# A change to a kernel

A Trainium2 kernel in raw Bass. Each change is traced through the code before it is run; then its result is given, and at the end why.

## The inputs

From the reference program:

~~~python
kernel_name = 'mk_prb_d1_jaxref_r4_78d7f6'
_drawn_inputs = setup_inputs
def setup_inputs(seed: int=0):
    np.random.seed(seed)
    _w = jnp.asarray
    def _L0_attn_setup():
        import jax, jax.numpy as jnp
        import numpy as np
        D_MODEL = 256
        D_STATE = 16
        D_CONV = 4
        EXPAND = 2
        D_INNER = D_MODEL * EXPAND
        B_SZ = 2
        SEQ = 1024
        key = jax.random.key(seed)
        ks = jax.random.split(key, 11)
        rn = lambda i, shape, scale=1.0: jax.random.normal(ks[i], shape, jnp.float32) * scale
        return {'x': rn(0, (B_SZ, SEQ, D_MODEL)), 'W_in': rn(1, (D_MODEL, D_INNER), D_MODEL ** (-0.5)), 'b_in': rn(2, (D_INNER,), 0.01), 'conv_w': rn(3, (D_INNER, 1, D_CONV), 0.1), 'conv_b': rn(4, (D_INNER,), 0.01), 'A': rn(5, (D_STATE, D_STATE), 0.1), 'Bp': rn(6, (D_STATE,)), 'Cp': rn(7, (D_STATE,)), 'Dp': rn(8, (1,)), 'W_out': rn(9, (D_INNER, D_MODEL), D_INNER ** (-0.5)), 'b_out': rn(10, (D_MODEL,), 0.01)}
    _L0_attn_in = _L0_attn_setup()
    def _L0_ffn_setup():
        import jax, jax.numpy as jnp
        import numpy as np
        NUM_HEADS = 16
        TOP_K = 2
        key = jax.random.key(seed)
        ks = jax.random.split(key, 5)
        B, S, D, E = (4, 512, 256, 8)
        scale = 0.02
        return {'x': jax.random.normal(ks[0], (B, S, D), dtype=jnp.float32), 'W_qkv': jax.random.normal(ks[1], (D, 3 * D), dtype=jnp.float32) * scale, 'b_qkv': jnp.zeros((3 * D,), dtype=jnp.float32), 'W_gate': jax.random.normal(ks[2], (D, E), dtype=jnp.float32) * scale, 'b_gate': jnp.zeros((E,), dtype=jnp.float32), 'W_experts': jax.random.normal(ks[3], (E, D, D), dtype=jnp.float32) * scale, 'b_experts': jnp.zeros((E, D), dtype=jnp.float32)}
    _L0_ffn_in = _L0_ffn_setup()
    _d = {'L0_attn_x': _L0_attn_in['x'], 'L0_attn_W_in': _L0_attn_in['W_in'], 'L0_attn_b_in': _L0_attn_in['b_in'], 'L0_attn_conv_w': _L0_attn_in['conv_w'], 'L0_attn_conv_b': _L0_attn_in['conv_b'], 'L0_attn_A': _L0_attn_in['A'], 'L0_attn_Bp': _L0_attn_in['Bp'], 'L0_attn_Cp': _L0_attn_in['Cp'], 'L0_attn_Dp': _L0_attn_in['Dp'], 'L0_attn_W_out': _L0_attn_in['W_out'], 'L0_attn_b_out': _L0_attn_in['b_out'], 'L0_ffn_W_qkv': _L0_ffn_in['W_qkv'], 'L0_ffn_b_qkv': _L0_ffn_in['b_qkv'], 'L0_ffn_W_gate': _L0_ffn_in['W_gate'], 'L0_ffn_b_gate': _L0_ffn_in['b_gate'], 'L0_ffn_W_experts': _L0_ffn_in['W_experts'], 'L0_ffn_b_experts': _L0_ffn_in['b_experts']}
    _x0 = _d['L0_attn_x']
    _d['L0_attn_x'] = jax.random.normal(jax.random.fold_in(jax.random.key(seed), 1), (8, 512, 256), dtype=_x0.dtype)
    del _x0
    return _d
def setup_inputs(seed=0):
    import zlib
    import numpy as np
    out = dict(_drawn_inputs(seed))
    spreads = {'L0_ffn_b_qkv': (0.0, 0.1),
     'L0_ffn_b_gate': (0.0, 0.273),
     'L0_ffn_b_experts': (0.0, 0.361)}
    factors = {'L0_attn_b_in': 8.0, 'L0_attn_b_out': 6.082, 'L0_ffn_W_qkv': 4.433}
    for name, (base, spread) in spreads.items():
        noise = np.random.default_rng([zlib.crc32(name.encode()), seed]).standard_normal(out[name].shape)
        drawn = base * np.exp(spread * noise) if base else spread * noise
        out[name] = jnp.asarray(drawn.astype(out[name].dtype))
    for name, factor in factors.items():
        out[name] = (out[name] * factor).astype(out[name].dtype)
    return out
~~~

## The kernel

This version passes the check below. Parts that the changes do not touch are left out, as marked.

~~~python
from collections import namedtuple
from contextlib import ExitStack
import concourse.bass as bass
from concourse import mybir
F32 = mybir.dt.float32
F32R = mybir.dt.float32r
ALU = mybir.AluOpType
ACT = mybir.ActivationFunctionType
AX = mybir.AxisListType
NB = 8
NG = 4 * NB
STEPS = 8 * NG
LAG = 11
END = STEPS + LAG + 5
NP = 3
NM = 4
W_QK, W_VG, W_E0, W_E1, W_IN, W_OUT, W_E2, W_E3 = range(8)
W_E = (W_E0, W_E1, W_E2, W_E3)
Unit = namedtuple("Unit", "kind b i t read bank use frees item before")
COST = {"T": 0.45, "V": 0.75, "Q": 1.42, "Z": 2.05, "Y": 1.42, "C": 0.45, "M": 1.42, "O": 1.5, "G": 2.8, "B": 0.55,
        "X": 0.15, "P": 0.45}
WANTED = {("T", i): -30 for i in range(2)}
WANTED.update({("V", i): -30 for i in range(4)})
WANTED.update({("Z", i): -20 for i in range(2)})
WANTED.update({("Q", i): -30 for i in range(4)})
WANTED.update({("Y", i): 4 * i - 8 for i in range(4)})
WANTED.update({("M", i): 2 * i for i in range(16)})
WANTED.update({("O", i): i // 2 * 8 + 6 + i % 2 * 2 for i in range(4)})
WANTED.update({("C", 0): -12, ("G", 0): -10, ("B", 0): -10, ("B", 1): -10, ("B", 2): -10, ("B", 3): -10})
def plan():
    steps = {t: [] for t in range(-2, END + 1)}
    at, xh, ln = {}, {0: -1}, {0: -1, 1: 2}
    steps[-1] = [(k, 0, i) for k, i in (("T", 0), ("T", 1), ("Q", 0), ("Q", 1), ("V", 0), ("V", 1), ("V", 2), ("V", 3))]
    for u in steps[-1]:
        at[u] = -1
    todo = [(k, b, i) for b in range(NB) for k, i in WANTED if b == 0 or k not in "GB"]
    todo = sorted((u for u in todo if u not in at), key=lambda u: 32 * u[1] + WANTED[u[0], u[2]])
    def after(key, k):
        return at[key] + k if key in at else END
    def soonest(kind, b, i):
        if kind == "T":
            return max([ln.get(b, END) + 5, 7] + [after(("M", b - 2, n), 1) for n in range(16) if b >= 2])
        if kind == "V":
            return max(after(("T", b, 1), 1), 32 * b - 18 if b > 1 else 0)
        if kind == "Q":
            return max(after(("T", b, 1), 1), 32 * b - 10 if i < 2 else 32 * b + 6 if b else 1)
        if kind == "G":
            return 2
        if kind == "B":
            return after(("G", 0, 0), 3)
        if kind == "Z":
            return max(xh[b] + 3, 4) if b in xh else END
        if kind == "Y":
            t = after(("Z", b, 1), 1) if i == 0 else after(("Y", b, i - 1), 4)
            return max(t, after(("B", 0, 3), 1)) if b == 0 else t
        if kind in "CM":
            return after(("V", b, 3), 8 if kind == "M" else 9)
        return max(after(("Y", b, i // 2 * 2 + 1), 9), after(("C", b, 0), 1))
    def fixed(t):
        pairs = (0 <= t < STEPS) + (LAG <= t < STEPS + LAG)
        return 0.45 * pairs + 1.05 * (LAG + 2 <= t < STEPS + LAG + 2 and (t - LAG) % 2 == 0)
    last, spent = STEPS + LAG - 3, 0.0
    for t in range(END):
        row = steps[t]
        left = sum(COST[u[0]] for u in todo) + sum(fixed(n) + (COST["X"] + COST["P"]) / 8 for n in range(t, last))
        spent = min(spent, 0.0) + left / max(last - t, 1) - fixed(t)
        g, rest = divmod(t - 8, 8)
        if rest == 0 and 0 <= g < NG:
            row.append(("X", g // 4, g))
            spent -= COST["X"]
        g, rest = divmod(t - LAG - 9, 8)
        if rest == 0 and 0 <= g < NG:
            row.append(("P", g // 4, g))
            spent -= COST["P"]
        while spent > 0:
            k = next((k for k, u in enumerate(todo) if soonest(*u) <= t), None)
            if k is None:
                break
            u = todo.pop(k)
            for u in [u, ("Z", u[1], 1)] if u[0] == "Z" else [u]:
                row.append(u)
                at[u] = t
                spent -= COST[u[0]]
            if u[0] == "Z":
                todo.remove(u)
            if u[0] == "Y" and u[2] == 3:
                xh[u[1] + 1] = max(ln[u[1] + 1] + 5, t + 1)
                ln[u[1] + 2] = max(32 * u[1] + 64 - 29, xh[u[1] + 1] + 1)
    assert not todo, todo
    for b in range(NB):
        assert max(at["Q", b, 0], at["Q", b, 1]) < 32 * b - 5 + 5 * (b == 0)
        assert max(at["Q", b, 2], at["Q", b, 3]) < 32 * b + 11
        assert b == 0 or at["C", b - 1, 0] < at["V", b, 3] + 6
        assert b < 2 or at["M", b - 2, 15] < at["V", b, 3] + 6
        assert b == 0 or xh[b - 1] + 3 < ln[b] + 5 and at["T", b - 1, 1] < ln[b] + 3
    units, n, item, uses, frees, held = {}, 0, 0, [0] * 3, [0] * 3, [None] * 3
    used, free = [-9] * 3, [-9] * 3
    for t, row in steps.items():
        units[t] = []
        for k, (kind, b, i) in enumerate(row):
# ... lines 101 to 110 left out
            item += 2 * (kind in "MO")
            held[bank] = u
            units[t].append(u)
    return units, xh, ln
AT, XH, LN = plan()
UNIT = {(u.kind, u.b, u.i): u for units in AT.values() for u in units}
KRYLOV = {("T", 1): (6, 7), ("Q", 0): (8,)}
GATE = [("m", "DVE", 0), ("s", "POOL", 0), ("e", "ACT", 1), ("z", "DVE", 2), ("r", "DVE", 2), ("g", "POOL", 2),
        ("x0", "DVE", 3), ("q0", "DVE", 3), ("w0", "POOL", 3), ("y0", "DVE", 4), ("k0", "DVE", 4), ("d", "DVE", 4),
        ("x1", "DVE", 4), ("q1", "DVE", 4), ("w1", "POOL", 4), ("y1", "DVE", 5), ("k1", "DVE", 5), ("t", "POOL", 5),
        ("c", "POOL", 5), ("h0", "POOL", 5), ("h1", "POOL", 5), ("l", "DVE", 6)]
ON = {name: on for name, on, _ in GATE}
def gate_at(t, engine):
    for b in range(NB):
        for name, on, late in GATE:
            if on == engine and UNIT["V", b, 3].t + 1 + late == t:
                yield b, name
def early(t):
    return AT[t - 1][-1:] if t - 1 in AT else []
def late(t):
    return AT[t][:-1] if t in AT else []
def store_at(b):
    return max(UNIT["P", b, 4 * b + 3].read + 1, UNIT["M", b, 15].read + 2, UNIT["O", b, 3].read + 2)
def gate_count(b, name):
    mine = [n for n, on, _ in GATE if on == ON[name]]
    return b * len(mine) + mine.index(name) + 1
def y_read(t):
    return [(u.b, u.i) for u in early(t) + late(t) if u.kind == "Y"]
def program(nc, x, wqk, bqk, wvg, bv, bg, win, bin_, cw, cwt, cb, A, AT_, Bp, Cp, Dp, wout, bout, wexp, bexp, out, kd, rd):
    ctx = ExitStack()
    with ctx:
        def sb(name, shape, dt=F32):
            return ctx.enter_context(nc.sbuf_tensor(name, shape, dt))
        def sem(name):
            return ctx.enter_context(nc.semaphore(name))
        def F(ap):
            return ap.bitcast(F32)
        PS = [ctx.enter_context(nc.psum_tensor(f"PS{i}", [128, 512], F32)) for i in range(4)]
        OB, FB = PS[0], PS[1:4]
        SB = ctx.enter_context(nc.psum_tensor("SB", [128, 2, 512], F32))
        TB = ctx.enter_context(nc.psum_tensor("TB", [128, 2, 512], F32))
        qst = sb("qst", [128, 3, 2, 512], F32R)
        kst = sb("kst", [128, 3, 2, 512], F32R)
        Pt = sb("Pt", [128, NP, 2, 512])
        uc = sb("uc", [128, 2, 512])
        with ExitStack() as start:
            raw2 = start.enter_context(nc.sbuf_tensor("raw2", [128, 2, 512], F32))
            raw3 = start.enter_context(nc.sbuf_tensor("raw3", [128, 2, 512], F32))
            tiny = start.enter_context(nc.sbuf_tensor("tiny", [128, 4, 512], F32))
            kprow = start.enter_context(nc.sbuf_tensor("kprow", [1, 768], F32))
            halves = start.enter_context(nc.sbuf_tensor("halves", [128, 2, 256], F32R))
# ... lines 162 to 167 left out
        qkh = sb("qkh", [128, 2, 512], F32R)
        qkl = sb("qkl", [128, 2, 512], F32R)
# ... lines 170 to 182 left out
        V = sb("V", [128, 2, 4, 16, 17])
# ... lines 184 to 187 left out
        ys = sb("ys", [128, 2, 512])
# ... lines 189 to 210 left out
        G = sb("G", [128, 6, 4, 8])
# ... lines 212 to 224 left out
        kp = kprow[0:1, :]
        Rraw = ys[:, :, :].rearrange("p a c -> p (a c)")[:, 0:640]
# ... lines 227 to 232 left out
        s_c = [sem(f"const_in{i}") for i in range(8)]
        s_x0 = [sem(f"x0_in{i}") for i in range(4)]
        s_x = [sem(f"x_in{i}") for i in range(3)]
        s_st = [sem(f"stack_in{i}") for i in range(3)]
        s_st0 = sem("first_stack_in")
        s_mr = [sem(f"max_rows_in{i}") for i in range(3)]
        s_kd, s_rd, s_rr = sem("kd_out"), sem("rd_out"), sem("rraw_in")
        s_bt, s_srs = sem("bias_rows_in"), sem("step_rows_in")
        s_br, s_be = sem("bias_raw_in"), sem("be_in")
        s_out = sem("stored")
        s_S, s_ST, s_PV = sem("S_done"), sem("ST_done"), sem("PV_done")
        s_full = [sem(f"bank_full{i}") for i in range(3)]
        s_kx, s_kr = sem("krylov_mm"), sem("response_mm")
# ... lines 246 to 248 left out
        s_xTh, s_V, s_qkh, s_zh = sem("xT_hi"), sem("V_copied"), sem("qk_hi"), sem("z_hi")
        s_th, s_yh, s_xh, s_mc = sem("tanh_done"), sem("y_hi"), sem("x_hi"), sem("mt_filled")
# ... lines 251 to 255 left out
        s_cv, s_y, s_rc = sem("conv_taps"), sem("y_done"), sem("recip_done")
        s_kv, s_kp, s_Rl = sem("krylov_copied"), sem("kernel_row"), sem("R_lo")
# ... lines 258 to 261 left out
        s_gate = {"DVE": sem("gate_vector"), "POOL": sem("gate_pool"), "ACT": sem("gate_scalar")}
        def kp_rows(w):
            return w.rearrange("(k p) n -> p k n", p=128)
# ... lines 265 to 280 left out
        C_A, C_AT, C_BP, C_CP, C_DP, C_BQ, C_BG, C_CW = range(8)
        def full(kind, b, i):
            u = UNIT[kind, b, i]
            return s_full[u.bank], u.use
        def freed(kind, b, i):
            u = UNIT[kind, b, i]
            return s_free[u.bank], u.frees
        def bank_read(u):
            return (s_mc, u.item + 2) if u.kind in "MO" else (s_free[u.bank], u.frees)
        def gate_done(b, name):
            return s_gate[ON[name]], gate_count(b, name)
        def stacked(g):
            return s_st[g % 3], 192 * (g // 3 + 1) - 96 * (g % 3 == 0)
        def max_rows(g):
            return s_mr[g % 3], 64 * (g // 3 + 1)
        def x_loaded(b):
            return s_x[b % 3], 16 * (b // 3 if b % 3 == 0 else b // 3 + 1)
        def half_stack(e, g, h, s):
            r, p = g % 3, 64 * (g % 2) + 32 * h
            b, half = g // 4, g % 4 // 2
            for i in (0, 1):
                e.wait_ge(*freed("Q", b, 2 * half + i))
            if g >= 3:
                e.wait_ge(s_ST, 8 * (g - 2))
            else:
                e.wait_ge(s_pad, 2 * g + 2)
            src = slice(p, p + 32)
            for k, (q_part, k_part) in enumerate(((qkh, qkh), (qkh, qkl), (qkl, qkh))):
                dst = slice(64 * h + 16 * k, 64 * h + 16 * k + 16)
                e.dma_start(F(qst[dst, r, :, :]), F(q_part[src, 0, :])).then_inc(s, 16)
                e.dma_start(F(kst[dst, r, :, :]), F(k_part[src, 1, :])).then_inc(s, 16)
        block = ctx.enter_context(nc.Block())
        @block.tensor
        def _(e):
            def three(P, pairs, start=True, stop=True):
                n, k, ins = 3 * len(pairs), 0, None
                for (lh, ll), (rh, rl) in pairs:
                    for u, v in ((lh, rh), (ll, rh), (lh, rl)):
                        ins = e.matmul(P, u, v, start=(start and k == 0), stop=(stop and k == n - 1))
                        k += 1
                return ins
            def unit(u):
# ... lines 323 to 341 left out
                elif u.kind == "V":
                    if i == 0:
                        e.wait_ge(*freed("T", b, 1))
                        if b == 0:
                            e.wait_ge(s_lo[W_VG], 1)
# ... lines 347 to 349 left out
                elif u.kind == "Q":
                    half, w = divmod(i, 2)
                    if i == 0:
                        e.wait_ge(*freed("T", b, 1))
                        if b == 0:
                            e.wait_ge(s_lo[W_QK], 1)
# ... lines 356 to 369 left out
                elif u.kind == "Y":
                    if i == 0:
                        e.wait_ge(*freed("Z", b, 1))
                        if b == 0:
                            e.wait_ge(s_lo[W_IN], 1)
                    ds = slice(128 * i, 128 * i + 128)
                    ins = three(P[:, :], [((winh[:, f, ds], winl[:, f, ds]), (zh[:, f, :], zl[:, f, :]))
# ... lines 377 to 388 left out
                elif u.kind == "O":
                    half, a2 = divmod(i, 2)
                    if a2 == 0:
                        e.wait_ge(s_yl, 4 * b + 2 * half + 2)
                        if half == 0:
                            e.wait_ge(*freed("C", b, 0))
                            if b == 0:
                                e.wait_ge(s_be, 48)
                                e.wait_ge(s_lo[W_OUT], 4)
                    for a in (2 * a2, 2 * a2 + 1):
                        o = P[:, 256 * (a % 2):256 * (a % 2) + 256]
# ... lines 400 to 405 left out
                elif u.kind == "G":
                    e.wait_ge(s_rr, 16)
                    e.wait_ge(s_pc, 2)
                    for c, (lo, n, r) in enumerate(((0, 512, 128), (128, 384, 128), (256, 256, 128), (384, 128, 128))):
# ... lines 410 to 416 left out
            def krylov(s):
                P = TB[:, s % 2, :]
                m = 1 << s
                pw, pt = Pm[:, s % 2, 0:16], Pm[:, s % 2, 16:32]
                if s == 0:
                    e.wait_ge(s_pm0, 2)
                    e.wait_ge(s_c[C_BP], 16)
                else:
                    e.wait_ge(s_kv, 2 * s)
                ins = e.matmul(P[0:16, 0:m], pt, V0[:, 0:m], start=True, stop=True)
                if s < 8:
                    e.matmul(P[0:16, 256:272], pt, pw, start=True, stop=True)
                    ins = e.matmul(P[0:16, 272:288], pw, pt, start=True, stop=True)
                ins.then_inc(s_kx, 1)
            def score(t):
                g, a, jj = t // 8, t % 8 // 2, t % 2
                if t:
                    e.wait_ge(s_mx, t)
                if t % 8 == 0:
                    e.wait_ge(*stacked(g))
                if t == 0:
                    e.wait_ge(s_st0, 96)
                for h in range(2):
                    rows = slice(64 * h, 64 * h + 48)
                    ins = e.matmul(SB[:, h, :], qst[rows, g % 3, jj, 128 * a:128 * a + 128], kst[rows, g % 3, jj, :],
                                   start=True, stop=True)
                ins.then_inc(s_S, 1)
            def turned(t):
# ... lines 445 to 447 left out
                else:
                    e.wait_ge(s_kp, 1)
                if t % 8 == 0:
                    e.wait_ge(*max_rows(g))
# ... lines 452 to 456 left out
            def values(m):
                g, a = m // 4, m % 4
                e.wait_ge(s_ex, 2 * m + 2)
                if a == 0:
                    if g:
                        e.wait_ge(s_ot, g)
                    else:
                        e.wait_ge(s_init, 1)
                        e.wait_ge(s_pc, 1)
                    if g % 4 == 0:
                        e.wait_ge(s_V, 4 * (g // 4) + 4)
                for j in range(4):
                    ins = e.matmul(OB[32 * j:32 * j + 17, :], V[:, g // 4 % 2, a, 4 * (g % 4) + j, :],
                                   Pt[:, (2 * m + j % 2) % NP, j // 2, :], start=(a == 0), stop=(a == 3))
                ins.then_inc(s_PV, 1)
            def idle_turns(n):
                for _ in range(n):
                    e.matmul(OB[:, 0:128], ident[:, :], ident[:, :], start=True, stop=True)
            e.wait_ge(s_id, 2)
            e.wait_ge(s_init, 1)
            idle_turns(5)
            for s in range(6):
                krylov(s)
                idle_turns(1)
            for t in range(-1, END):
                if 0 <= t < STEPS:
                    score(t)
                if LAG <= t < STEPS + LAG:
                    turned(t - LAG)
                m, odd = divmod(t - LAG - 2, 2)
                if odd == 0 and 0 <= m < STEPS // 2:
                    values(m)
                for u in AT[t]:
                    unit(u)
                    if t == -1:
                        for s in KRYLOV.get((u.kind, u.i), ()):
                            krylov(s)
                        if (u.kind, u.i) == ("Q", 1):
                            e.wait_ge(s_kv, 17)
                            e.wait_ge(s_c[C_CP], 16)
                            e.matmul(TB[0:1, 1, :], cpc[:, :], V0[:, :], start=True, stop=True).then_inc(s_kr, 1)
                if t == -1:
                    idle_turns(10)
        @block.scalar
        def _(e):
            def split(w):
                stg, src, hi, lo, sc = stages[w]
                e.wait_ge(s_w[w], 16)
                e.activation(hi, stg, ACT.Copy, scale=sc).then_inc(s_hi[w], 1)
            def mt_copy(item, P, scale=None):
                if item >= NM:
                    e.wait_ge(s_mt, item - NM + 1)
                if scale is None:
                    return e.copy(mt[:, item % NM, :], P)
                return e.activation(mt[:, item % NM, :], P, ACT.Copy, scale=scale)
            def unit(u):
                P, b, i = FB[u.bank], u.b, u.i
                if u.kind in "PG" or u.kind == "Z" and i == 0:
                    return
                e.wait_ge(s_full[u.bank], u.use)
                if u.kind == "X":
                    if i:
                        e.wait_ge(*max_rows(i - 1))
                    e.copy(mh[:, :], P[0:16, 0:128]).then_inc(s_mh, 1)
                elif u.kind == "T":
                    if b == 1 and i == 0:
                        e.wait_ge(s_lo[W_E2], 1)
                        e.wait_ge(s_lo[W_E3], 1)
                    e.copy(xTh[b % 2][:, i, :], P[:, :]).then_inc(s_xTh, 1)
                elif u.kind == "V":
                    if b >= 2 and i == 0:
                        e.wait_ge(s_PV, 16 * (b - 1))
                    e.copy(V[:, b % 2, i, :, 0:16], P[:, 0:256].rearrange("p (h d) -> p h d", h=16)).then_inc(s_V, 1)
                elif u.kind == "Q":
                    half, w = divmod(i, 2)
                    g = 4 * b + 2 * half
                    if w == 0:
                        if g:
                            e.wait_ge(*stacked(g - 1))
                            if g == 2:
                                e.wait_ge(s_st0, 96)
                        else:
                            e.wait_ge(s_c[C_BQ], 16)
                    m = 2 * w + half
                    e.activation(qkh[:, w, :], P[:, :], ACT.Identity, bias=bq[:, m:m + 1]).then_inc(s_qkh, 1)
                elif u.kind == "Z":
                    e.wait_ge(*full("Z", b, 0))
                    for f in range(2):
                        e.copy(zh[:, f, :], FB[UNIT["Z", b, f].bank][:, :]).then_inc(s_zh, 1)
                elif u.kind == "Y":
                    n = 4 * b + i
                    if n >= 2:
                        e.wait_ge(s_cv, 4 * n - 4)
                    else:
                        e.wait_ge(s_lo[W_OUT], 4)
                    e.copy(uc[:, i % 2, :], P[:, :]).then_inc(s_free[u.bank], 1)
                elif u.kind == "C":
                    if b:
                        e.wait_ge(*full("O", b - 1, 1))
                    e.copy(cT[:, :], P[0:72, :]).then_inc(s_free[u.bank], 1)
                elif u.kind == "M":
                    a, e2 = i % 4, i // 4
                    if i == 0:
                        e.wait_ge(*gate_done(b, "c"))
                    for k in range(2):
                        c = 2 * e2 + k
                        mt_copy(u.item + k, P[:, 256 * k:256 * k + 256], cpad[:, b % 2, a, c:c + 1]).then_inc(s_mc, 1)
                elif u.kind == "O":
                    for k in range(2):
                        mt_copy(u.item + k, P[:, 256 * k:256 * k + 256]).then_inc(s_mc, 1)
                elif u.kind == "B":
                    if i == 0:
                        e.wait_ge(s_lo[W_E0], 1)
                        e.wait_ge(s_lo[W_E1], 1)
                    e.copy(Bt[:, i, :], P[:, :]).then_inc(s_free[u.bank], 1)
            def tanh(b, d):
                n = 4 * b + d
                e.wait_ge(s_cv, 4 * n + 4)
                if n:
                    e.wait_ge(s_yl, n)
                else:
                    e.wait_ge(*full("B", 0, 3))
                e.activation(th[:, :], ys[:, d % 2, :], ACT.Tanh, scale=0.5).then_inc(s_th, 1)
            def y_hi(b, d):
                e.wait_ge(s_y, 4 * b + d + 1)
                if b:
                    e.wait_ge(*full("O", b - 1, d // 2 * 2 + 1))
                elif d == 0:
                    e.wait_ge(*full("B", 0, 3))
                e.copy(yh[:, d, :], th[:, :]).then_inc(s_yh, 1)
            def x_hi(b, a):
                e.wait_ge(s_xn, 4 * b + a + 1)
                if b and a == 0:
                    e.wait_ge(*full("Y", b - 1, 3))
                e.copy(xhn[:, a, :], xn[:, a, :]).then_inc(s_xh, 1)
            def krylov(s):
                P = TB[:, s % 2, :]
                m = 1 << s
                e.wait_ge(s_kx, s + 1)
                if s < 8:
                    e.copy(Pm[:, (s + 1) % 2, :], P[0:16, 256:288]).then_inc(s_kv, 1)
                e.copy(V0[:, m:2 * m], P[0:16, 0:m]).then_inc(s_kv, 1)
            def at_start(t):
                if t == 0:
                    split(W_E0)
                elif t == 2:
                    e.wait_ge(s_rr, 16)
                    e.copy(Rh[:, :], Rraw).then_inc(s_Rh, 1)
                elif t == 1:
                    split(W_E1)
# ... lines 607 to 617 left out
            for i in (C_A, C_AT, C_BP):
                e.dma_start(*small[i]).then_inc(s_c[i], 16)
            e.dma_start(stages[W_QK][0], kp_rows(wqk)).then_inc(s_w[W_QK], 16)
            for i in (C_CP, C_DP):
                e.dma_start(*small[i]).then_inc(s_c[i], 16)
            e.dma_start(stages[W_VG][0], kp_rows(wvg)).then_inc(s_w[W_VG], 16)
            e.wait_ge(s_c[C_A], 16)
            e.wait_ge(s_c[C_AT], 16)
            for k in range(2):
                e.activation(Pm[:, 0, 16 * k:16 * k + 16], am[:, k, :], ACT.Tanh).then_inc(s_pm0, 1)
            for s in range(6):
                krylov(s)
            split(W_QK)
            for t in range(-1, END + 1):
                for u in early(t):
                    unit(u)
                T = t - LAG
                if 0 <= T < STEPS:
# ... lines 636 to 638 left out
                    else:
                        e.wait_ge(s_lo[(W_QK, W_VG, W_IN)[T]], 1)
                    e.activation(Pt[:, T % NP, :, :], TB[:, :, :], ACT.Exp, scale=0.25).then_inc(s_ex, 1)
                g, rest = divmod(t - LAG - 8, 8)
# ... lines 643 to 650 left out
                for u in late(t):
                    unit(u)
                    if t == -1:
                        if (u.kind, u.i) == ("T", 1):
                            split(W_VG)
                        for s in KRYLOV.get((u.kind, u.i), ()):
                            krylov(s)
                        if (u.kind, u.i) == ("Q", 1):
                            e.wait_ge(s_kr, 1)
                            e.wait_ge(s_id, 3)
                            e.copy(kp[:, 256:768], TB[0:1, 1, :]).then_inc(s_kp, 1)
                            e.wait_ge(s_kp, 1)
                            e.wait_ge(s_c[C_DP], 16)
                            e.activation(kp[:, 256:257], kp[:, 256:257], ACT.Identity,
                                         bias=dpc[:, :]).then_inc(s_kp, 1)
                for b, d in y_read(t - 6):
                    y_hi(b, d)
                for b, d in y_read(t - 4):
                    tanh(b, d)
                for b in range(NB):
                    if 0 <= t - XH[b] < 4:
                        x_hi(b, t - XH[b])
# ... lines 673 to 677 left out
        def _(e):
            def split(w):
                stg, src, hi, lo, sc = stages[w]
                e.wait_ge(s_hi[w], 1)
                if w == W_OUT:
                    for a in range(4):
                        e.scalar_tensor_tensor(out=lo[:, a, :], in0=stg[:, a, :], scalar=sc, in1=F(hi)[:, a, :],
                                               op0=ALU.mult, op1=ALU.subtract).then_inc(s_lo[w], 1)
                else:
                    e.tensor_tensor(lo, stg, F(hi), ALU.subtract).then_inc(s_lo[w], 1)
            def conv(b, d, s):
                y, v, n = ys[:, d % 2, :], uc[:, d % 2, :], 4 * b + d
                if s == 0:
                    e.wait_ge(*freed("Y", b, d))
                    if n >= 2:
                        e.wait_ge(s_y, n - 1)
                    else:
                        e.wait_ge(*full("G", 0, 0))
                        e.wait_ge(s_Rl, 1)
                        if n == 0:
                            e.wait_ge(s_c[C_CW], 16)
                    if b == 0:
                        e.wait_ge(*freed("B", 0, d))
                    ins = e.scalar_tensor_tensor(out=y, in0=v, scalar=cwc[:, d, 3:4], in1=Bt[:, d, :],
                                                 op0=ALU.mult, op1=ALU.add)
                else:
                    e.wait_ge(s_cv, 4 * n + s)
                    ins = e.scalar_tensor_tensor(out=y[:, s:512], in0=v[:, 0:512 - s], scalar=cwc[:, d, 3 - s:4 - s],
                                                 in1=y[:, s:512], op0=ALU.mult, op1=ALU.add)
                ins.then_inc(s_cv, 1)
            def unit(u):
                P, b, i = FB[u.bank], u.b, u.i
                if u.kind == "X":
                    e.wait_ge(s_mh, i + 1)
                    ins = e.tensor_tensor(ml[:, :], P[0:16, 0:128], F(mh[:, :]), ALU.subtract)
                elif u.kind == "P":
                    return normalise(i)
                elif u.kind == "T":
                    e.wait_ge(s_xTh, 2 * b + i + 1)
                    ins = e.tensor_tensor(xTl[b % 2][:, i, :], P[:, :], F(xTh[b % 2][:, i, :]), ALU.subtract)
                elif u.kind == "V":
                    e.wait_ge(s_V, 4 * b + i + 1)
                    if i == 0:
                        if b:
                            e.wait_ge(*gate_done(b - 1, "c"))
                        else:
                            e.wait_ge(s_c[C_BG], 16)
                    ins = e.tensor_tensor(G[:, 0, i, :], P[:, 256:264], bgb[:, :], ALU.add)
                elif u.kind == "Q":
                    half, w = divmod(i, 2)
                    m = 2 * w + half
                    e.wait_ge(s_qkh, 4 * b + i + 1)
                    ins = e.scalar_tensor_tensor(out=qkl[:, w, :], in0=P[:, :], scalar=bq[:, m:m + 1],
                                                 in1=F(qkh[:, w, :]), op0=ALU.add, op1=ALU.subtract)
                elif u.kind == "Z" and i == 1:
                    for f in range(2):
                        v = UNIT["Z", b, f]
                        e.wait_ge(s_zh, 2 * b + f + 1)
                        e.tensor_tensor(zl[:, f, :], FB[v.bank][:, :], F(zh[:, f, :]),
                                        ALU.subtract).then_inc(s_free[v.bank], 1)
                    return
                elif u.kind == "G":
                    e.wait_ge(s_full[u.bank], u.use)
                    e.wait_ge(s_init, 6)
                    ins = e.tensor_copy(srow[:, 3:515], P[0:1, :])
                else:
                    return
                ins.then_inc(s_free[u.bank], 1)
            def normalise(g):
# ... lines 747 to 749 left out
                if g:
                    e.wait_ge(*freed("P", (g - 1) // 4, g - 1))
                e.reciprocal(rc[:, :].unsqueeze(2), O4[:, :, 16:17]).then_inc(s_rc, 1)
                e.wait_ge(s_rc, g + 1)
# ... lines 754 to 759 left out
                def bc(v):
                    return v.unsqueeze(2).to_broadcast([128, 4, 8])
                def after(*names):
                    for k in names:
                        e.wait_ge(*gate_done(b, k))
# ... lines 765 to 819 left out
            def at_start(t):
# ... lines 821 to 825 left out
                elif t == 2:
                    e.wait_ge(s_Rh, 1)
                    e.tensor_tensor(Rl[:, :], Rraw, F(Rh[:, :]), ALU.subtract).then_inc(s_Rl, 1)
                elif t == 4:
                    split(W_IN)
# ... lines 831 to 835 left out
            def largest(t):
                g, a, jj = t // 8, t % 8 // 2, t % 2
                e.wait_ge(s_S, t + 1)
                if t % 8 == 0 and g >= 2:
                    e.wait_ge(*full("X", (g - 2) // 4, g - 2))
                e.tensor_reduce(mx[:, g % 2, 0:2, 4 * jj + a], SB[:, :, :], AX.X, ALU.max).then_inc(s_mx, 1)
            e.memset(OB[:, :], 0.0).then_inc(s_init, 1)
            e.memset(F(cst[:, :, :]), 0.0).then_inc(s_init, 1)
# ... lines 844 to 848 left out
            for k in range(9):
                layer_norm(0, k)
            split(W_QK)
            for t in range(-1, END + 1):
                if 0 <= t < STEPS:
                    largest(t)
                for s in range(4):
                    for b, d in y_read(t - s - 1):
                        conv(b, d, s)
                for u in early(t):
                    unit(u)
                for u in late(t):
                    unit(u)
# ... lines 862 to 878 left out
        def _(e):
            last = {}
            def acc_settled(b, a):
                if (b, a) in last:
                    e.wait_ge(*last[b, a])
                else:
                    e.wait_ge(s_xn, 4 * b + a + 1)
            def grow(item, b, a):
                e.wait_ge(s_mc, item + 1)
                acc_settled(b, a)
                v = acc[:, b % 3, a, :]
                e.tensor_tensor(v, v, mt[:, item % NM, :], ALU.add).then_inc(s_mt, 1)
                last[b, a] = s_mt, item + 1
            def add_attention(g):
                b, c = g // 4, 64 * (g % 4)
                v = acc[:, b % 3, :, c:c + 64]
                e.wait_ge(*freed("P", b, g))
                for a in range(4):
                    acc_settled(b, a)
                e.tensor_tensor(v, v, at[:, :].rearrange("p (a c) -> p a c", a=4), ALU.add).then_inc(s_ad, 1)
                for a in range(4):
                    last[b, a] = s_ad, g + 1
            def gate(b, name):
                def bc(v):
                    return v.unsqueeze(2).to_broadcast([128, 4, 8])
# ... lines 904 to 932 left out
            def split(w):
                stg, src, hi, lo, sc = stages[w]
                e.wait_ge(s_hi[w], 1)
                e.tensor_tensor(lo, stg, F(hi), ALU.subtract).then_inc(s_lo[w], 1)
            def unit(u):
                if u.kind in "MO":
                    for k in range(2):
                        grow(u.item + k, u.b, u.i % 4 if u.kind == "M" else 2 * (u.i % 2) + k)
                elif u.kind == "P":
                    add_attention(u.i)
# ... lines 943 to 947 left out
            e.wait_ge(s_id, 2)
            e.memset(kp, 0.0).then_inc(s_id, 1)
            e.wait_ge(s_id, 3)
            for h in range(2):
                e.memset(F(kst[64 * h + 32:64 * h + 64, 0, :, :]), -1.0).then_inc(s_pad, 1)
                e.wait_ge(s_pad, h + 1)
            e.wait_ge(s_ve, 1)
# ... lines 955 to 957 left out
            for r in (1, 2):
                for h in range(2):
                    e.memset(F(kst[64 * h + 32:64 * h + 64, r, :, :]), -1.0).then_inc(s_pad, 1)
                    e.wait_ge(s_pad, 2 * r + h + 1)
            for k in range(8):
                e.memset(wr[:, k:k + 1], float(8 - k)).then_inc(s_wr, 1)
            e.memset(V[:, :, :, :, 16:17], 1.0).then_inc(s_pc, 1)
            e.memset(onesf, 1.0).then_inc(s_pc, 1)
            half_stack(e, 0, 1, s_st0)
            e.wait_ge(s_kp, 2)
            print(kp, kp.ap, kp.offset)
            e.dma_start(Rraw, bass.AP(kp.tensor, kp.offset + 128, [[kp.ap[0][0], 1], [-1, 128], [1, 640]])).then_inc(s_rr, 16)
            for t in range(-1, END + 1):
                for u in early(t) + late(t):
                    unit(u)
                for b, name in gate_at(t, "POOL"):
                    gate(b, name)
                for b in range(1, NB):
# ... lines 976 to 993 left out
        def _(e):
            def load_const(c):
                e.dma_start(*small[c]).then_inc(s_c[c], 16)
            def load_w(w):
                e.dma_start(stages[w][0], kp_rows(stages[w][1])).then_inc(s_w[w], 16)
            def load_x(b):
                e.dma_start(acc[:, b % 3, :, :], x[b].rearrange("(a p) d -> p a d", p=128)).then_inc(s_x[b % 3], 16)
            def stack(g):
                for h in range(2):
                    half_stack(e, g, h, s_st[g % 3])
            def max_row(g):
                e.wait_ge(*freed("X", g // 4, g))
                for h in range(2):
                    for k, m in enumerate((mh, ml)):
                        row = slice(64 * h + 48 + k, 64 * h + 49 + k)
                        e.dma_start(F(qst[row, g % 3, :, :]), F(m[8 * h:8 * h + 8, :])).then_inc(s_mr[g % 3], 16)
            def store(b):
                e.wait_ge(s_ad, 4 * b + 4)
                e.wait_ge(s_mt, max(UNIT["O", b, 3].item, UNIT["M", b, 15].item) + 2)
                e.dma_start(out[b].rearrange("(a p) d -> p a d", p=128), acc[:, b % 3, :, :]).then_inc(s_out, 16)
            for a in range(4):
# ... lines 1015 to 1018 left out
            load_w(W_E1)
            e.dma_start(bwr[0:4, :], cwt).then_inc(s_bt, 16)
            e.dma_start(bwr[4:5, :], cb).then_inc(s_bt, 16)
            e.dma_start(binr, bin_).then_inc(s_bt, 16)
            for part, src in ((slice(32, 40), bexp), (slice(40, 41), bout), (slice(41, 42), bv)):
                e.dma_start(tiny[part, 2, 0:256], src).then_inc(s_br, 16)
            for w in (W_IN, W_E2, W_OUT):
                load_w(w)
            half_stack(e, 0, 0, s_st[0])
            stack(1)
            load_x(1)
            load_w(W_E3)
            load_x(2)
            for t in range(0, END + 2):
                g, rest = divmod(t + 5, 8)
                if rest == 0 and 2 <= g < NG:
                    stack(g)
                if t == 3:
                    e.wait_ge(*freed("G", 0, 0))
                    e.wait_ge(s_kr, 1)
                    for k, shift in enumerate((0, 1, 2, 3, 3)):
                        e.dma_start(srs[k:k + 1, :], srow[:, shift:shift + 512]).then_inc(s_srs, 16)
                if t == 10:
                    e.wait_ge(s_bl, 1)
                    e.wait_ge(s_init, 3)
                    for part, src in ((slice(0, 10), bhi), (slice(10, 20), blo), (slice(20, 28), bhi[0:8, :])):
                        e.dma_start(F(be[part, :]), F(src)).then_inc(s_be, 16)
                g, rest = divmod(t - 8, 8)
                if rest == 0 and 0 <= g < NG:
# ... lines 1048 to 1055 left out
def kernel(**inputs):
# ... lines 1057 to 1061 left out
    def heads(w):
        s = w.shape[:-1]
        return w.reshape(*s, -1, 2, 2, 16).swapaxes(-1, -2).reshape(*s, -1)
# ... lines 1065 to 1088 left out
    arrays, args = {}, []
    for name, a in lay.items():
        a = _np.ascontiguousarray(a)
        arrays[f"in_{name}"] = a
        args.append(nc.dram_tensor(f"in_{name}", a.shape, _mybir.dt.from_np(a.dtype), kind="ExternalInput").ap())
    o = nc.dram_tensor("out_0", (8, 512, 256), _mybir.dt.float32, kind="ExternalOutput").ap()
    kd = nc.dram_tensor("kd", (1, 768), _mybir.dt.float32, kind="Internal").ap()
    rd = nc.dram_tensor("rd", (128, 896), _mybir.dt.float32, kind="Internal").ap()
    program(nc, *args, o, kd, rd)
    r = _run(nc, [arrays], core_ids=[0])
    return r.results[0]["out_0"]
~~~

## The check

Each version is built for the chip and then run in the instruction-level simulator with its race detector on. The run must end, and the outputs must be finite and agree with the reference within bounds. A version can fail by a data race, a semaphore race, a deadlock, NaN or inf, wrong values, a read of memory that it has not written, or a refusal by the build. The simulator fills memory that was never written with NaN and refuses most reads of bytes that still belong to an earlier tile.

## Change 1, to the kernel above

~~~diff
--- before.py
+++ after.py
@@ -19,6 +19,8 @@
 Unit = namedtuple("Unit", "kind b i t read bank use frees item before")
 COST = {"T": 0.45, "V": 0.75, "Q": 1.42, "Z": 2.05, "Y": 1.42, "C": 0.45, "M": 1.42, "O": 1.5, "G": 2.8, "B": 0.55,
         "X": 0.15, "P": 0.45}
+VECTOR = {"T": {1: 0.7}, "V": {1: 0.2}, "Q": {1: 0.8}, "Z": {1: 1.4}, "P": {1: 0.7}, "X": {1: 0.3},
+          "Y": {2: 1.1, 3: 1.1, 4: 1.1, 5: 1.1, 6: 0.85}}
 WANTED = {("T", i): -30 for i in range(2)}
 WANTED.update({("V", i): -30 for i in range(4)})
 WANTED.update({("Z", i): -20 for i in range(2)})
@@ -35,6 +37,13 @@
         at[u] = -1
     todo = [(k, b, i) for b in range(NB) for k, i in WANTED if b == 0 or k not in "GB"]
     todo = sorted((u for u in todo if u not in at), key=lambda u: 32 * u[1] + WANTED[u[0], u[2]])
+    vector = [1.25 * (0 <= t < STEPS) for t in range(END + 40)]
+    def load(kind, b, i, t):
+        for k, us in VECTOR.get(kind, {}).items():
+            vector[t + k] += us
+        if (kind, i) == ("V", 3):
+            for k in (3, 4, 5, 6):
+                vector[t + k] += 0.6
     def after(key, k):
         return at[key] + k if key in at else END
     def soonest(kind, b, i):
@@ -63,14 +72,16 @@
     for t in range(END):
         row = steps[t]
         left = sum(COST[u[0]] for u in todo) + sum(fixed(n) + (COST["X"] + COST["P"]) / 8 for n in range(t, last))
-        spent = min(spent, 0.0) + left / max(last - t, 1) - fixed(t)
+        spent = min(spent, 0.0) + max(left / max(last - t, 1), vector[t] + 0.3) - fixed(t)
         g, rest = divmod(t - 8, 8)
         if rest == 0 and 0 <= g < NG:
             row.append(("X", g // 4, g))
+            load(*row[-1], t)
             spent -= COST["X"]
         g, rest = divmod(t - LAG - 9, 8)
         if rest == 0 and 0 <= g < NG:
             row.append(("P", g // 4, g))
+            load(*row[-1], t)
             spent -= COST["P"]
         while spent > 0:
             k = next((k for k, u in enumerate(todo) if soonest(*u) <= t), None)
@@ -81,11 +92,15 @@
                 row.append(u)
                 at[u] = t
                 spent -= COST[u[0]]
+                if u[0] != "Z" or u[2] == 0:
+                    load(*u, t)
             if u[0] == "Z":
                 todo.remove(u)
             if u[0] == "Y" and u[2] == 3:
                 xh[u[1] + 1] = max(ln[u[1] + 1] + 5, t + 1)
                 ln[u[1] + 2] = max(32 * u[1] + 64 - 29, xh[u[1] + 1] + 1)
+                for k, us in ((0, 1.2), (1, 1.2), (3, 0.85), (4, 0.85)):
+                    vector[ln[u[1] + 2] + k] += us
     assert not todo, todo
     for b in range(NB):
         assert max(at["Q", b, 0], at["Q", b, 1]) < 32 * b - 5 + 5 * (b == 0)
@@ -114,7 +129,7 @@
     return units, xh, ln
 AT, XH, LN = plan()
 UNIT = {(u.kind, u.b, u.i): u for units in AT.values() for u in units}
-KRYLOV = {("T", 1): (6, 7), ("Q", 0): (8,)}
+KRYLOV = {("T", 1): (2, 3), ("Q", 0): (4,), ("Q", 1): (5,), ("V", 0): (6,), ("V", 1): (7,), ("V", 2): (8,)}
 GATE = [("m", "DVE", 0), ("s", "POOL", 0), ("e", "ACT", 1), ("z", "DVE", 2), ("r", "DVE", 2), ("g", "POOL", 2),
         ("x0", "DVE", 3), ("q0", "DVE", 3), ("w0", "POOL", 3), ("y0", "DVE", 4), ("k0", "DVE", 4), ("d", "DVE", 4),
         ("x1", "DVE", 4), ("q1", "DVE", 4), ("w1", "POOL", 4), ("y1", "DVE", 5), ("k1", "DVE", 5), ("t", "POOL", 5),
@@ -136,7 +151,7 @@
     return b * len(mine) + mine.index(name) + 1
 def y_read(t):
     return [(u.b, u.i) for u in early(t) + late(t) if u.kind == "Y"]
-def program(nc, x, wqk, bqk, wvg, bv, bg, win, bin_, cw, cwt, cb, A, AT_, Bp, Cp, Dp, wout, bout, wexp, bexp, out, kd, rd):
+def program(nc, x, wqk, bqk, wvg, bv, bg, win, bin_, cw, cwt, cb, A, AT_, Bp, Cp, Dp, wout, bout, wexp, bexp, out):
     ctx = ExitStack()
     with ctx:
         def sb(name, shape, dt=F32):
@@ -236,7 +251,7 @@
         s_st = [sem(f"stack_in{i}") for i in range(3)]
         s_st0 = sem("first_stack_in")
         s_mr = [sem(f"max_rows_in{i}") for i in range(3)]
-        s_kd, s_rd, s_rr = sem("kd_out"), sem("rd_out"), sem("rraw_in")
+        s_rr = sem("rraw_in")
         s_bt, s_srs = sem("bias_rows_in"), sem("step_rows_in")
         s_br, s_be = sem("bias_raw_in"), sem("be_in")
         s_out = sem("stored")
@@ -298,17 +313,18 @@
         def half_stack(e, g, h, s):
             r, p = g % 3, 64 * (g % 2) + 32 * h
             b, half = g // 4, g % 4 // 2
-            for i in (0, 1):
-                e.wait_ge(*freed("Q", b, 2 * half + i))
             if g >= 3:
                 e.wait_ge(s_ST, 8 * (g - 2))
             else:
                 e.wait_ge(s_pad, 2 * g + 2)
             src = slice(p, p + 32)
-            for k, (q_part, k_part) in enumerate(((qkh, qkh), (qkh, qkl), (qkl, qkh))):
-                dst = slice(64 * h + 16 * k, 64 * h + 16 * k + 16)
-                e.dma_start(F(qst[dst, r, :, :]), F(q_part[src, 0, :])).then_inc(s, 16)
-                e.dma_start(F(kst[dst, r, :, :]), F(k_part[src, 1, :])).then_inc(s, 16)
+            for w, stack, low in ((0, qst, 2), (1, kst, 1)):
+                e.wait_ge(s_qkh, 4 * b + 2 * half + w + 1)
+                for k in [n for n in range(3) if n != low] + [low]:
+                    if k == low:
+                        e.wait_ge(*freed("Q", b, 2 * half + w))
+                    dst = slice(64 * h + 16 * k, 64 * h + 16 * k + 16)
+                    e.dma_start(F(stack[dst, r, :, :]), F((qkl if k == low else qkh)[src, w, :])).then_inc(s, 16)
         block = ctx.enter_context(nc.Block())
         @block.tensor
         def _(e):
@@ -474,10 +490,10 @@
                     e.matmul(OB[:, 0:128], ident[:, :], ident[:, :], start=True, stop=True)
             e.wait_ge(s_id, 2)
             e.wait_ge(s_init, 1)
-            idle_turns(5)
-            for s in range(6):
+            idle_turns(10)
+            for s in range(2):
                 krylov(s)
-                idle_turns(1)
+                idle_turns(2)
             for t in range(-1, END):
                 if 0 <= t < STEPS:
                     score(t)
@@ -491,12 +507,12 @@
                     if t == -1:
                         for s in KRYLOV.get((u.kind, u.i), ()):
                             krylov(s)
-                        if (u.kind, u.i) == ("Q", 1):
+                            idle_turns(2 * (u.kind == "T"))
+                        if (u.kind, u.i) == ("V", 3):
                             e.wait_ge(s_kv, 17)
                             e.wait_ge(s_c[C_CP], 16)
                             e.matmul(TB[0:1, 1, :], cpc[:, :], V0[:, :], start=True, stop=True).then_inc(s_kr, 1)
-                if t == -1:
-                    idle_turns(10)
+                            idle_turns(4)
         @block.scalar
         def _(e):
             def split(w):
@@ -625,7 +641,7 @@
             e.wait_ge(s_c[C_AT], 16)
             for k in range(2):
                 e.activation(Pm[:, 0, 16 * k:16 * k + 16], am[:, k, :], ACT.Tanh).then_inc(s_pm0, 1)
-            for s in range(6):
+            for s in range(2):
                 krylov(s)
             split(W_QK)
             for t in range(-1, END + 1):
@@ -655,7 +671,7 @@
                             split(W_VG)
                         for s in KRYLOV.get((u.kind, u.i), ()):
                             krylov(s)
-                        if (u.kind, u.i) == ("Q", 1):
+                        if (u.kind, u.i) == ("V", 2):
                             e.wait_ge(s_kr, 1)
                             e.wait_ge(s_id, 3)
                             e.copy(kp[:, 256:768], TB[0:1, 1, :]).then_inc(s_kp, 1)
@@ -663,6 +679,9 @@
                             e.wait_ge(s_c[C_DP], 16)
                             e.activation(kp[:, 256:257], kp[:, 256:257], ACT.Identity,
                                          bias=dpc[:, :]).then_inc(s_kp, 1)
+                            e.wait_ge(s_kp, 2)
+                            e.dma_start(Rraw, bass.AP(kp.tensor, kp.offset + 128, [[kp.ap[0][0], 1], [-1, 128], [1, 640]])
+                                        ).then_inc(s_rr, 16)
                 for b, d in y_read(t - 6):
                     y_hi(b, d)
                 for b, d in y_read(t - 4):
@@ -964,9 +983,6 @@
             e.memset(V[:, :, :, :, 16:17], 1.0).then_inc(s_pc, 1)
             e.memset(onesf, 1.0).then_inc(s_pc, 1)
             half_stack(e, 0, 1, s_st0)
-            e.wait_ge(s_kp, 2)
-            print(kp, kp.ap, kp.offset)
-            e.dma_start(Rraw, bass.AP(kp.tensor, kp.offset + 128, [[kp.ap[0][0], 1], [-1, 128], [1, 640]])).then_inc(s_rr, 16)
             for t in range(-1, END + 1):
                 for u in early(t) + late(t):
                     unit(u)
@@ -1022,13 +1038,12 @@
             e.dma_start(binr, bin_).then_inc(s_bt, 16)
             for part, src in ((slice(32, 40), bexp), (slice(40, 41), bout), (slice(41, 42), bv)):
                 e.dma_start(tiny[part, 2, 0:256], src).then_inc(s_br, 16)
-            for w in (W_IN, W_E2, W_OUT):
+            load_x(1)
+            for w in (W_IN, W_E2, W_OUT, W_E3):
                 load_w(w)
             half_stack(e, 0, 0, s_st[0])
+            load_x(2)
             stack(1)
-            load_x(1)
-            load_w(W_E3)
-            load_x(2)
             for t in range(0, END + 2):
                 g, rest = divmod(t + 5, 8)
                 if rest == 0 and 2 <= g < NG:
@@ -1092,8 +1107,6 @@
         arrays[f"in_{name}"] = a
         args.append(nc.dram_tensor(f"in_{name}", a.shape, _mybir.dt.from_np(a.dtype), kind="ExternalInput").ap())
     o = nc.dram_tensor("out_0", (8, 512, 256), _mybir.dt.float32, kind="ExternalOutput").ap()
-    kd = nc.dram_tensor("kd", (1, 768), _mybir.dt.float32, kind="Internal").ap()
-    rd = nc.dram_tensor("rd", (128, 896), _mybir.dt.float32, kind="Internal").ap()
-    program(nc, *args, o, kd, rd)
+    program(nc, *args, o)
     r = _run(nc, [arrays], core_ids=[0])
     return r.results[0]["out_0"]
~~~

### Trace

1. Hunks in order. `VECTOR`, `vector`, `load` and the new `spent` formula change the pace at which `plan` places units. `KRYLOV` moves Krylov steps 2 to 8 to later points of step -1. `program` loses `kd`, `rd`, `s_kd`, `s_rd`. `half_stack` waits per operand on `s_qkh`, then on `freed("Q", ...)` for the low part only, and reorders its DMAs. The tensor engine gets other `idle_turns` counts (bank `OB`), two Krylov steps up front, and the response matmul (`TB` bank 1) after V3. The scalar engine copies `kp` after V2 and issues the `Rraw` DMA; Pool loses its wait on `s_kp`, a print and that DMA. The sync queue moves `load_x(1)`, `load_x(2)` and `load_w(W_E3)`. The host drops two tensors.

2. Plan arithmetic. `vector` has END + 40 = 312 entries with END = 272. `load` adds at most 6 to t, so at most index 277. The layer-norm entries reach `ln + 4`: the last `ln` is near 32*7 + 35 = 259, or `xh + 1` with `xh` at most t + 1, so about 277. No index leaves the list. `load(*row[-1], t)` unpacks ("X", b, g) into three names correctly. In the Z pair only i = 0 is charged, and `todo.remove(u)` still sees ("Z", b, 1).

3. Can the new pace trip an assertion? The old term is inside `max(...)`, so any single step's allowance is not smaller than before for the same remaining work; the tendency is earlier placement. Lower bounds remain in `soonest`: V(b) at 32b-18, Q at 32b-10 or 32b+6, Y four apart, O nine after Y. C(b) needs V(b,3)+9, so at least 32b-9, while O(b-1,1) is wanted at 32b-24. T(b) waits for all M(b-2). Deadlines are eased by earlier work. The full table cannot be formed by hand, and part of `plan` is left out; no printed line fails. For V(2), `e.wait_ge(s_PV, 16)` is met by m = 15 at t = 11+2+30 = 43, before 2*32-18 = 46.

4. `half_stack` contents. Previously q parts were (qkh, qkh, qkl) and k parts (qkh, qkl, qkh). Now `low` is 2 for `qst`: order 0, 1, 2 with qkl at 2. For `kst`, low is 1: order 0, 2, 1 with qkl at 1. Each source is `[src, w, :]`, w = 0 for q and 1 for k. There are still six DMAs and 96 increments, so `stacked(0)` = 96 from sync and `s_st0` = 96 from Pool, and `stacked(1)` = 192. Correct.

5. Is qkh written before its DMA? Q unit i = 2*half + w is the (4b+i+1)-th activation with `.then_inc(s_qkh, 1)`, all on the scalar engine. The wait `4 * b + 2 * half + w + 1` equals it: group 0 waits 1 then 2; group 6 (b=1, half=1) waits 7 then 8. The increment is attached to the producing instruction. The qkl read keeps `freed("Q", b, 2 * half + w)`, fired by the subtraction that writes qkl. Both closed.

6. Is qkh overwritten while a DMA reads it? The next Q with w = 0 waits `stacked(g - 1)`, and g = 2 also waits `s_st0`. Group g-2 has another semaphore. Its coverage is the tensor engine: `score` waited `stacked(g-2)` at t = 8g-16, while Q of g is placed at 8g-10 or later, and scalar waits `s_full` from that matmul. For g = 2, Q(0,2) is at t >= 1 after `score(0)` waited on both halves. Vector writes qkl after `s_qkh`, hence after the same waits. Closed.

7. Are the destinations free? For g >= 3 the kept wait `s_ST, 8 * (g - 2)` covers reads of group g-3: group 3 waits 8. For g < 3 the kept `s_pad` wait of 2g+2 covers Pool's -1 fill of rows 32 to 63, including k = 2's rows 32 to 47. The dropped early Q wait also implied earlier Vector work; PE's Q matmul waited `freed("T", b, 1)` and `s_lo[W_QK]`, so `s_qkh` carries that too.

8. Krylov handshake. PE issues 0 and 1; step 1 waits `s_kv` 2, given by scalar's step 0. After T1, step 2 waits 4 and step 3 waits 6, and scalar runs 2 then 3 after its own T1. Steps 4 to 8 follow Q0, Q1, V0, V1, V2 on both engines. Step 8 waits 16 and scalar adds one copy, giving 17. `late(-1)` excludes V3 but includes V2, so scalar reaches every step. TB alternates, and the 2s wait covers the previous reads of either bank.

9. Does scalar after V2 block PE at V3? Scalar waits `s_kr`, which PE raises after V3's matmuls. V3 needs a bank freed by an earlier unit; scalar has already handled T0 to V2, and Vector frees them without `s_kr`. V3's scalar copy is in `early(0)`, but the response matmul needs only `s_kv` 17 and `C_CP`, a DMA already issued. No cycle. `turned(0)` waits `s_kp` before reusing TB.

10. `OB` idle matmuls: `s_init` 1 orders them after the memset, and all end before t = 0; `values` first writes at t = 13 with `start=(a == 0)`. Extra turns touch the same columns 0:128. Harmless.

11. The `Rraw` DMA from scalar. `kp` is zeroed by Pool, and scalar waits `s_id` 3 before its copy. The copy raises `s_kp` to 1, the activation to 2, and the new `e.wait_ge(s_kp, 2)` stands before the DMA, so completion rather than issue is awaited. Offsets run from 128-127 = 1 to 128+639 = 767, inside 768. The source stays on one partition, with later steps inside its row; the destination has 128 partitions. It neither casts nor accumulates, and the Trainium skill's DMA page allows plain copies from the ACT queue. Sixteen increments meet `s_rr, 16` in G and at t = 2. Earlier users of `ys` could be in left-out lines; the printed first writer after it, `conv`, waits full G and `s_Rl`.

12. Pool no longer waits `s_kp` 2. Its splits wait `s_hi`; the E0 split on scalar comes at t = 0, after `kp`. `grow` waits `s_mc`, and `add_attention` waits freed P. Parts of `gate` and its loop are left out; nothing printed leaned on the old wait.

13. Moved loads. `load_w` and `load_x` have no waits, so could a moved target be busy? The reuse guards point to separate stages: exp waits `s_lo` of QK, VG, IN; Y waits W_OUT; T of b = 1 waits E2 and E3; B waits E0 and E1. `acc` slots 1 and 2 are first writes by printed lines, each with its own `s_x`. The stage table is left out. W_E3 now precedes `half_stack`'s wait, so an alias there is the residual risk. Sync blocking in `half_stack(0,0)` delays `load_x(2)` only until Q(0,1), which needs neither.

14. Removed `s_kd`, `s_rd`, `kd`, `rd` appear in no other printed line; the call and the signature match.

15. No printed fault remains. The riskiest new access is the DMA of qkh before the low part exists; the exact `s_qkh` count closes the read, and `stacked(g - 1)` with score order closes the overwrite. The forecast is a pass, with the unseen aliases and recomputed schedule as doubt.

Verdict before the run: it passes the check (chance of passing: 82 in 100).

### Result

The version failed with a data race.

~~~text
RaceCondition: Single-core race (core 0)
READ(ys) without proper synchronization with prior op WRITE(ys) which is DVE instruction #171, but this READ is only synchronized with DVE instructions through #170.
Prior Instruction I-7973 : DVE TensorScalarPtr wait:S[conv_taps]>=23 out=[dt.float32@ys_set+515:[[1024, 128], [1, 509]]] in=[dt.float32@uc_set+512:[[1024, 128], [1, 509]], dt.float32@cwc_set+4:[[16, 128], [1, 1]], dt.float32@ys_set+515:[[1024, 128], [1, 509]]] op0=AluOpType.mult reverse0=False op1=AluOpType.add reverse1=False apply_transpose=False is_tensor_scalar_addr=False is_scalar_tensor_tensor=True is_tensor_tensor_scan=False negate_second_output=False  update:S[conv_taps]++1
Current Instruction I-5575 : ACT Activation wait:S[y_lo]>=5 out=[dt.float32@th_set:[[512, 128], [1, 512]]] in=[dt.float32@ys_set+512:[[1024, 128], [1, 512]], 0, 0.5, 0] func=ActivationFunctionType.Tanh  update:S[tanh_done]++1
~~~

## Trying a fix

Tanh's `y_lo` wait of 5 gives n = 5, unit Y(1,1); the write waiting `conv_taps` 23 is its tap s = 3. `soonest` spaces Y placements by four, but `early` delays a unit that is last in its row by one step and `late` does not. So a last-in-row Y(1,1) followed four steps later by a Y(1,2) that is not last gives reads three apart. At one t, Vector then issues Y(1,2)'s tap 0 before Y(1,1)'s tap 3. Tap 0 raises `conv_taps` to 24, satisfying tanh's `4 * n + 4` before #171. The new `spent` line changed the placements and exposed this. A repair can keep increments in unit order; running the older unit's tap first does so without replanning.

~~~diff
--- before.py
+++ after.py
@@ -872,5 +872,5 @@
                 if 0 <= t < STEPS:
                     largest(t)
-                for s in range(4):
+                for s in (3, 2, 1, 0):
                     for b, d in y_read(t - s - 1):
                         conv(b, d, s)
~~~

Reads of consecutive Y units are at least three steps apart, so only tap 3 of one and tap 0 of the next can share a step. Tap 3 now comes first, so 24 means that all taps of n = 5 ended; the `uc` waits regain their order too. Tap 3 needs only the preceding tap, so moving it forward adds no cycle. The remaining risk is a later fault in the new schedule or in the left-out gate and y lines. Chance of passing: 83 in 100.

The patched version passed the check.

The run confirms that tap order alone was enough: the change's new pacing stayed and the check passed, though the patched version was not run on a chip. The patch cures the fault. It only swaps taps that share a step, adds no wait and gives up no part of the change. The order still rests on the spacing in `soonest`: reads two steps apart would break the count again, and no assertion in the printed part of `plan` tests for that.

## Why change 1 failed

A wait on a shared counter names a particular instruction only while the increments arrive in the order that the count assumes. For `s_cv` that means all four taps of one unit before any tap of the next. The rule comes from the code and the message.

Before the change the vector loop was the same. Its schedule evidently produced no harmful three-step gap, since that version passed.

A chip could be harmed too: the engines run in parallel, as the Trainium skill's overview states, and nothing else holds Tanh while Vector still adds into `ys`.

The trace in hindsight. Step 3 is where it went wrong. It recorded "Y four apart" and judged the new pace against `plan`'s assertions and one `s_PV` wait, concluding that earlier work eases deadlines. It assumed that moving units cannot disturb what Vector issues between them.

No step ran `for s in range(4): for b, d in y_read(t - s - 1)` for two neighbouring Y units, with `early` and `late` applied to both. Listing the taps issued in the one step that they share, and setting them beside `e.wait_ge(s_cv, 4 * n + 4)`, would have shown the borrowed increment.

Step 3 also gave V(b) a lower bound of 32b-18 for every b; the code has `32 * b - 18 if b > 1 else 0`, so its bound on C fails for b = 1. Its Q bound of 32b+6 fails for b = 0, where the code starts the second half from 1. Step 2's `xh` at most t + 1 leaves out `ln[u[1] + 1] + 5` in the same `max`, though no index leaves the list. Step 15's claim of no printed fault falls with the tap order that the message exposed.

To carry over. When a change re-times a generated schedule, take the smallest spacing the planner allows, including a unit deferred by `early`, and check that every shared counter still receives its increments in the order its waits assume.
